# A change to a kernel

A Trainium2 kernel in raw Bass. Each change is traced through the code before it is run; then its result is given, and at the end why.

## The inputs

From the reference program:

~~~python
kernel_name = 'mk_perceiver_d2_seqx_r4_9baca3'
~~~

The reference program's inputs, by name, type and shape:

~~~text
x: float32 [1, 128, 256]
ctx_1024: float32 [1, 12544, 256]
mask_BxSxS2_bf1: bool [1, 128, 12544]
L0_xattn_Wq: float32 [256, 256]
L0_xattn_Wkv: float32 [256, 512]
L0_xattn_Wo: float32 [256, 256]
L0_attn_Wq: float32 [256, 768]
L0_attn_Wk: float32 [256, 768]
L0_attn_Wv: float32 [256, 1536]
L0_attn_Wg: float32 [256, 1536]
L0_attn_Wo: float32 [1536, 256]
L0_attn_conv_q: float32 [768, 4]
L0_attn_conv_k: float32 [768, 4]
L0_attn_conv_v: float32 [1536, 4]
L0_attn_Wgk: float32 [256, 12]
L0_attn_Wb: float32 [256, 12]
L0_attn_b_b: float32 [12]
L0_attn_A_log: float32 [12]
L0_attn_dt_bias: float32 [12]
L0_attn_g_norm_weight: float32 [128]
L0_ffn_router_w: float32 [8, 256]
L0_ffn_router_b: float32 [8]
L0_ffn_expert_w: float32 [8, 256, 256]
L0_ffn_expert_b: float32 [8, 256]
L1_xattn_Wq: float32 [256, 256]
L1_xattn_bq: float32 [256]
L1_xattn_Wk: float32 [256, 256]
L1_xattn_bk: float32 [256]
L1_xattn_Wv: float32 [256, 256]
L1_xattn_bv: float32 [256]
L1_attn_Wqkv: float32 [768, 256]
L1_attn_Wout: float32 [256, 256]
L1_attn_Wgate: float32 [256, 256]
L1_attn_bgate: float32 [256]
L1_attn_decay_param: float32 [16]
L1_ffn_Wg: float32 [256, 8]
L1_ffn_bg: float32 [8]
L1_ffn_We: float32 [8, 256, 256]
L1_ffn_be: float32 [8, 256]
~~~

## The kernel

This version passes the check below. Parts that the changes do not touch are left out, as marked.

~~~python
from contextlib import ExitStack
import concourse.bass as bass
from concourse import mybir
F32 = mybir.dt.float32
BF16 = mybir.dt.bfloat16
U8 = mybir.dt.uint8
ALU = mybir.AluOpType
ACT = mybir.ActivationFunctionType
AX = mybir.AxisListType
P = 128
D = 256
DC = D // P
# ... lines 13 to 40 left out
GH = 4
# ... lines 42 to 44 left out
E = 8
HL, DL = 16, 16
def build(nc, a, out):
# ... lines 48 to 50 left out
    def S(name):
        if name not in sems:
            sems[name] = nc.alloc_semaphore(name)
        return sems[name]
# ... lines 55 to 64 left out
    def nth(name):
        counts[name] = counts.get(name, 0) + 1
        return counts[name]
    def bc(ap, axis, shape):
        return ap.unsqueeze(axis).to_broadcast(shape)
    def wcols(w, c=DC):
        return w.rearrange("(c p) n -> p c n", c=c)
    def sb(st, name, shape, dt=F32):
        return st.enter_context(nc.sbuf_tensor(name, shape, dt))
# ... lines 74 to 79 left out
    with ctx:
        psum = ctx.enter_context(nc.psum_tensor("bank", [P, 8, 512], F32))
        bank = [psum[:, i, :] for i in range(8)]
        bankb = [b.bitcast(BF16) for b in bank]
        keep = ctx.enter_context(ExitStack())
        xres = sb(keep, "xres", [P, D])
        ident = sb(keep, "ident", [P, P])
# ... lines 87 to 93 left out
        stats = sb(keep, "stats", [P, 6])
        mv = sb(keep, "mv", [P, 2])
        rstd = sb(keep, "rstd", [P, 1])
        xn = sb(keep, "xn", [P, D])
        hT = sb(keep, "hT", [P, DC, P])
        def ln_dve(dve, tag):
            dve.bn_stats(stats[:], xres[:]).then_inc(S(tag + "_stats"), 1)
            dve.wait_ge(S(tag + "_stats"), nth(tag + "_stats"))
            dve.bn_aggr(mv[:], stats[:]).then_inc(S(tag + "_var"), 1)
            dve.wait_ge(S(tag + "_var"), nth(tag + "_var"))
            dve.wait_ge(S(tag + "_rstd"), 2)
            dve.tensor_scalar(xn[:], xres[:], mv[:, 0:1], rstd[:, 0:1], ALU.subtract, ALU.mult).then_inc(S(tag + "_xn"), 1)
            dve.wait_ge(S(tag + "_xn"), nth(tag + "_xn"))
# ... lines 107 to 117 left out
        def spin(pe, b, n):
            for _ in range(n):
                pe.matmul(bank[b][:, 0:P], ident[:], ident[:], start=True, stop=True)
# ... lines 121 to 317 left out
        with nc.Block() as block:
# ... lines 319 to 420 left out
            def _(pe):
# ... lines 422 to 510 left out
                def step(c, s, n, plan=PE0):
# ... lines 512 to 532 left out
            def _(dve):
# ... lines 534 to 570 left out
                def rescale(c, s):
                    dve.wait_ge(S("acc0"), 4 * c + 1)
                    dve.wait_ge(S("f0"), c + 1)
                    dve.tensor_tensor(acc0[:], acc0[:], bc(f0[:, s, :], 2, [P, H0, D0 + 1]), ALU.mult).then_inc(S("acc0"), 1)
                    for half in range(2):
                        dve.wait_ge(S("acc0"), 4 * c + 2 + half)
                        dve.tensor_tensor(acc0[:, :, D0], acc0[:, :, D0], den0[:, s, :, half],
                                          ALU.add).then_inc(S("acc0"), 1)
                    dve.wait_ge(S("ob0"), c + 1)
                    dve.tensor_tensor(acc0[:, :, 0:D0], acc0[:, :, 0:D0],
                                      bank[OB][:, 0:D].rearrange("p (h d) -> p h d", h=H0),
                                      ALU.add).then_inc(S("acc0"), 1)
                def penalty(c, s, n):
# ... lines 584 to 586 left out
                    dve.tensor_scalar(pen0[:], mask0[:, s], MASKED, -MASKED, ALU.mult,
                                      ALU.add).then_inc(S("pen0"), 1)
# ... lines 589 to 607 left out
                def step(c, s, n):
# ... lines 609 to 619 left out
                def last(c, s, n):
# ... lines 621 to 628 left out
            def _(act):
                first_scalar(act)
                def side(op, c, s, n):
# ... lines 632 to 639 left out
                    elif op[0] == "W":
                        act.wait_ge(S("WT1_psum"), 1)
                        act.copy(WTq[:].rearrange("p k o -> p (k o)"), bank[OB]).then_inc(S("WT1"), 1)
# ... lines 643 to 670 left out
                    elif op[0] == "F":
                        act.wait_ge(S("dm0"), c + 1)
                        act.activation(f0[:, s, :], dm0[:, s, :], ACT.Exp).then_inc(S("f0"), 1)
                def exps(c, s, half, h):
# ... lines 675 to 678 left out
                def take_exps(t):
                    act.wait_ge(S("pt0"), t + 1)
                    act.wait_ge(S("pv0"), CT * (NCH - 1))
                    act.copy(pT0[:, t].rearrange("p h q -> p (h q)"), bank[SX[t % 4]][:]).then_inc(S("pTa0"), 1)
                def read_out(c):
                    act.wait_ge(S("pv0"), CT * (c + 1))
                    act.wait_ge(S("acc0"), 4 * c + 1)
                    act.copy(ots0[:], bank[OT][:, 0:H0 // 2 * P]).then_inc(S("ots0"), 1)
                for op in ACT0[1:5] + ("W0",) + ACT0[5:]:
                    side(op, 0, 0, 0)
                def step(c, s, n):
# ... lines 690 to 697 left out
                def last(c, s, n):
# ... lines 699 to 748 left out
        def b4(i):
            return bank[i][:].rearrange("p (h t) -> p h t", h=GH)
# ... lines 751 to 755 left out
        with nc.Block() as block:
# ... lines 757 to 764 left out
            def _(pool):
# ... lines 766 to 770 left out
                def add_taps(g):
# ... lines 772 to 774 left out
                    pool.tensor_tensor(c, t[3], t[2], ALU.add).then_inc(S("tapsum"), 1)
                    pool.wait_ge(S("tapsum"), nth("tapsum"))
                    pool.tensor_tensor(c, c, t[1], ALU.add).then_inc(S("tapsum"), 1)
                    pool.wait_ge(S("tapsum"), nth("tapsum"))
                    pool.tensor_tensor(c, c, t[0], ALU.add).then_inc(S("convp"), 1)
# ... lines 780 to 786 left out
                pool.tensor_tensor(DT[:], Ec[:], bc(tri[:], 1, [P, NH, P]), ALU.mult).then_inc(S("DT"), 1)
# ... lines 788 to 792 left out
                pool.tensor_tensor(sg[:], sg[:], bc(gnw[:], 1, [P, NH, DV]), ALU.mult).then_inc(S("sgw"), 1)
# ... lines 794 to 797 left out
            def _(dve):
# ... lines 799 to 802 left out
                dve.reciprocal(rd0[:], rd0[:]).then_inc(S("o0step"), 1)
# ... lines 804 to 807 left out
                dve.tensor_tensor(o3, acc0[:, :, 0:D0], bc(rd0[:], 2, [P, H0, D0]), ALU.mult).then_inc(S("o0"), 1)
                dve.wait_ge(S("o0"), nth("o0"))
                dve.wait_ge(S("x1_psum"), 1)
                dve.tensor_tensor(xres[:], xres[:], bank[6][:, 0:D], ALU.add).then_inc(S("x1"), 1)
# ... lines 812 to 814 left out
                dve.tensor_tensor(gz[:], bank[7][:, 0:2 * NH], gbias[:], ALU.add).then_inc(S("gstep"), 1)
# ... lines 816 to 825 left out
                dve.tensor_scalar(ge[:], ge[:], 1.0, None, ALU.add).then_inc(S("ge1"), 1)
                dve.wait_ge(S("ge1"), nth("ge1"))
                dve.reciprocal(beta[:], ge[:, NH:]).then_inc(S("beta"), 1)
                dve.wait_ge(S("beta"), nth("beta"))
                dve.wait_ge(S("softplus"), 1)
                dve.tensor_tensor(gp[:], gp[:], ge[:, 0:NH], ALU.add).then_inc(S("gstep"), 1)
# ... lines 832 to 835 left out
                dve.tensor_tensor(R[:], bc(tri[:], 1, [P, NH, P]), bc(gk[:], 2, [P, NH, P]), ALU.mult).then_inc(S("R"), 1)
# ... lines 837 to 852 left out
                dve.tensor_scalar(nk[:], bank[ZB[0]][:, 0:NH], 1e-6, None, ALU.add).then_inc(S("nk"), 1)
                dve.wait_ge(S("nk"), 1)
                dve.reciprocal(ck[:], nk[:]).then_inc(S("ck"), 1)
                dve.wait_ge(S("ck"), 1)
                dve.tensor_tensor(ck[:], ck[:], beta[:], ALU.mult).then_inc(S("ck"), 1)
                for g in range(NG):
# ... lines 859 to 862 left out
                    dve.tensor_tensor(U[:, hb(g)], AT[:, hb(g)], bc(level[:, 0], 1, [P, GH, P]), ALU.mult).then_inc(S("Ustep"), 1)
                    dve.wait_ge(S("Ustep"), g + 1)
                    dve.tensor_tensor(U[:, hb(g)], U[:, hb(g)], bc(ident[:], 1, [P, GH, P]), ALU.add).then_inc(S("U1"), 1)
                    dve.wait_ge(S("U1"), g + 1)
                    dve.transpose(X[:, hb(g)], U[:, hb(g)]).then_inc(S("X1"), 1)
                def values_rows(g):
                    dve.wait_ge(S("vT"), g + 1)
                    dve.tensor_tensor(vt[:, hb(g)], b4(SIDE[g]), bc(rk[:, hb(g)], 2, [P, GH, P]), ALU.mult).then_inc(S("vt"), 1)
# ... lines 871 to 873 left out
                for n in range(1, NL + 1):
                    for g in range(NG):
# ... lines 876 to 879 left out
                        dve.tensor_tensor(Z[:, hb(g)], b4(ZB[g]), bc(level[:, n], 1, [P, GH, P]), ALU.mult).then_inc(S("Z"), 1)
                    if n == NL:
                        query_rows(2)
                    for g in range(NG):
                        dve.wait_ge(S("XZ"), NG * (n - 1) + g + 1)
                        if n < NL:
                            if n == 1:
                                dve.wait_ge(S("X1"), g + 1)
                            dve.tensor_tensor(X[:, hb(g)], X[:, hb(g)], b4(XB[g]), ALU.subtract).then_inc(S("X"), 1)
                        else:
                            dve.wait_ge(S("U"), NG * (NL - 2) + g + 1)
                            dve.tensor_tensor(U[:, hb(g)], U[:, hb(g)], b4(XB[g]), ALU.subtract).then_inc(S("U5"), 1)
                    if n == 3:
                        dve.wait_ge(S("n2q"), 1)
                        dve.tensor_scalar(tq[:], bank[SIDE[0]][:, 0:NH], 1e-6, DV * LN_EPS * DK, ALU.add, ALU.mult).then_inc(S("tq"), 1)
# ... lines 895 to 901 left out
                for g in range(NG):
                    dve.wait_ge(S("dmm"), g + 1)
                    dve.wait_ge(S("w"), g + 1)
                    dve.tensor_tensor(w[HALF:, hb(g)], w[HALF:, hb(g)], b4(ZB[g])[HALF:], ALU.subtract).then_inc(S("dl"), 1)
                dve.wait_ge(S("sgw"), 1)
                dve.wait_ge(S("tq"), 1)
                def normalised(g):
                    dve.wait_ge(S("og"), g + 1)
                    dve.wait_ge(S("rms"), g + 1)
                    dve.tensor_tensor(oh[:, hb(g)], oh[:, hb(g)], bc(ss[:, hb(g)], 2, [P, GH, DV]), ALU.mult).then_inc(S("on"), 1)
                for g in range(NG):
                    dve.wait_ge(S("osq"), g + 1)
                    dve.tensor_reduce(ss[:, hb(g)], Z[:, hb(g)], AX.X, ALU.add).then_inc(S("ss"), 1)
                    dve.wait_ge(S("ss"), 2 * g + 1)
                    dve.tensor_tensor(ss[:, hb(g)], ss[:, hb(g)], tq[:, hb(g)], ALU.add).then_inc(S("ss"), 1)
                    dve.tensor_tensor(oh[:, hb(g)], b4(XB[g]), sg[:, hb(g)], ALU.mult).then_inc(S("og"), 1)
# ... lines 918 to 921 left out
                dve.tensor_tensor(xres[:], xres[:], bank[SIDE[0]][:, 0:D], ALU.add).then_inc(S("x2"), 1)
                dve.wait_ge(S("x2"), nth("x2"))
            @block.scalar
            def _(act):
# ... lines 926 to 933 left out
                def keep_rows(g):
                    b0, n = GROUPS[g]
                    act.wait_ge(S("cproj"), g + 1)
                    act.copy(xpad[:, b0:b0 + n, TAPS - 1:], b4(GBANK[g])[:, 0:n]).then_inc(S("qcopy"), 1)
# ... lines 938 to 952 left out
                def gate(g):
                    act.wait_ge(S("gproj"), g + 1)
                    act.activation(sg[:, hb(g)], b4(SIDE[g]), ACT.Silu).then_inc(S("sg"), 1)
# ... lines 956 to 966 left out
                act.copy(oT0[:].rearrange("p k t -> p (k t)"), bank[7][:, 0:D]).then_inc(S("o0T"), 1)
# ... lines 968 to 971 left out
                act.activation(nA[:], nA[:], ACT.Exp).then_inc(S("nA"), 1)
                act.wait_ge(S("ge_in"), 1)
                act.activation(ge[:], ge[:], ACT.Exp).then_inc(S("ge"), 1)
# ... lines 975 to 986 left out
                for g in range(NG):
                    act.wait_ge(S("dsum"), g + 1)
                    act.activation(Ek[:, hb(g)], b4(DB[g]), ACT.Exp).then_inc(S("Ek"), 1)
# ... lines 990 to 1020 left out
                for g in range(NG):
                    act.wait_ge(S("wmm"), g + 1)
                    act.copy(w[:, hb(g)], b4(XB[g])).then_inc(S("w"), 1)
                for g in range(NG):
                    act.wait_ge(S("zmm"), g + 1)
                    act.copy(Z[HALF:, hb(g)], b4(ZB[g])[HALF:]).then_inc(S("z"), 1)
                for g in range(NG):
                    act.wait_ge(S("omm"), g + 1)
                    act.activation(Z[:, hb(g)], b4(XB[g]), ACT.Square).then_inc(S("osq"), 1)
                def expert(i):
                    act.wait_ge(S("e0T_psum"), i + 1)
                    act.copy(eT0[:, :, i, :], bank[EBANK[i]][:].rearrange("p (k o) -> p k o", k=DC)).then_inc(S("e0T"), 1)
                for i in range(4):
                    expert(i)
                for g in range(NG):
                    act.wait_ge(S("oT_psum"), g + 1)
                    act.copy(oT[:, hb(g)], b4(ZB[g])).then_inc(S("oT"), 1)
# ... lines 1038 to 1043 left out
            def _(pe):
# ... lines 1045 to 1051 left out
                def project(g):
                    b0, n = GROUPS[g]
                    for j in range(n):
                        b = b0 + j
                        for k in range(DC):
                            ins = pe.matmul(bank[GBANK[g]][:, j * P:(j + 1) * P], Wc[:, k, b * P:(b + 1) * P], hT[:, k, :],
                                            start=(k == 0), stop=(k == DC - 1))
                    ins.then_inc(S("cproj"), 1)
                def gate(g):
                    for k in range(DC):
                        ins = pe.matmul(bank[SIDE[g]][:], hT[:, k, :], Wg[:, k, g * 512:(g + 1) * 512],
# ... lines 1063 to 1091 left out
                spin(pe, 4, 2)
                pe.wait_ge(S("o0"), 1)
                for k in range(DC):
                    ins = pe.transpose(bank[7][:, k * P:(k + 1) * P], o0[:, k * P:(k + 1) * P], ident[:])
# ... lines 1096 to 1104 left out
                spin(pe, 3, 2)
                pe.wait_ge(S("ln1_hT"), 1)
                pe.wait_ge(S("gw_in"), 16 * GW_LOADS)
                for k in range(DC):
                    ins = pe.matmul(bank[7][:, 0:2 * NH], hT[:, k, :], Wgb[:, k, :], start=(k == 0), stop=(k == DC - 1))
# ... lines 1110 to 1122 left out
                spin(pe, 2, 5)
# ... lines 1124 to 1199 left out
                def expert(i):
                    if i in (2, 3, 7):
                        pe.wait_ge(S("e0T"), EFREED[i])
                    if EBANK[i] in XB and i < 7:
                        pe.wait_ge(S("og"), XB.index(EBANK[i]) + 1)
                    for k in range(DC):
                        for c in range(DC):
                            ins = pe.transpose(bank[EBANK[i]][:, (k * DC + c) * P:(k * DC + c + 1) * P],
                                               ew[:, i * DC + c, k * P:(k + 1) * P], ident[:])
                    ins.then_inc(S("e0T_psum"), 1)
                pe.wait_ge(S("ew0_in"), 16)
                for i in range(4):
                    expert(i)
                for g in range(NG):
                    pe.wait_ge(S("on"), g + 1)
                    heads(g, ZB[g], lambda h: oh[:, h], None, "oT_psum", True)
                    if g == 0:
                        expert(4)
                        expert(5)
                    if g:
                        into_rows(g - 1)
                into_rows(NG - 1)
                expert(6)
                expert(7)
# ... lines 1224 to 1230 stand in the diff
            rw = sb(mo, "rw" + tag, [E, D])
            rb = sb(mo, "rb" + tag, [P, E])
            eb = sb(mo, "eb" + tag, [E, D])
            order = sb(mo, "order" + tag, [P, E])
            lg = sb(mo, "lg" + tag, [P, E])
            lx = sb(mo, "lx" + tag, [P, E])
            best = sb(mo, "best" + tag, [P, 1])
            pick = sb(mo, "pick" + tag, [P, E])
            eq = sb(mo, "eq" + tag, [P, E])
            chosen = sb(mo, "chosen" + tag, [P, E])
# ... lines 1241 to 1246 stand in the diff
                if last:
                    pe.wait_ge(S(n("eT")), 2 * g + 2)
# ... lines 1249 to 1254 stand in the diff
                if router_rows:
                    sp.dma_start(rw[:], router).then_inc(S(n("rw_in")), 16)
                else:
                    sp.dma_start(rwT[:], wcols(router)).then_inc(S(n("rw_in")), 16)
                sp.dma_start(rb[:], router_bias.partition_broadcast(P)).then_inc(S(n("rb_in")), 16)
                sp.dma_start(eb[:], expert_bias).then_inc(S(n("eb_in")), 16)
                if loads:
                    loads(sp)
                if last:
                    sp.wait_ge(S(n("x")), 1)
                    sp.dma_start(out.rearrange("b q d -> (b q) d"), xres[:]).then_inc(S("out"), 16)
                    sp.wait_ge(S("out"), 16)
            def mixture_gpsimd(pool):
                for e in range(E):
                    pool.memset(order[:, e:e + 1], float(E - e)).then_inc(S(n("order")), 1)
                ln_pool(pool, n("ln"))
                if clears:
                    clears(pool)
            def mixture_tensor(pe):
                if last:
                    pe.wait_ge(S(n("eT")), 5)
                spin(pe, 3 if last else 7, 6 if last else 3)
                ln_pe(pe, n("ln"), 0)
                spin(pe, 3 if last else 7, 2)
                pe.wait_ge(S(n("rw_in")), 16)
                if router_rows:
                    for k in range(DC):
                        ins = pe.transpose(bank[1][:, k * E:(k + 1) * E], rw[:, k * P:(k + 1) * P], ident[0:E, 0:E])
                    ins.then_inc(S(n("rwT_psum")), 1)
                    pe.wait_ge(S(n("rwT")), 1)
                pe.wait_ge(S(n("ln_hT")), 1)
                if last:
                    pe.wait_ge(S(n("eT")), E)
# ... lines 1288 to 1300 stand in the diff
                    act.copy(rwT[:].rearrange("p k e -> p (k e)"), bank[1][:, 0:DC * E]).then_inc(S(n("rwT")), 1)
                ln_act(act, n("ln"), 0)
                act.wait_ge(S(n("shifted")), 1)
                act.activation(ex[:], lx[:], ACT.Exp).then_inc(S(n("ex")), 1)
# ... lines 1305 to 1314 stand in the diff
                dve.tensor_scalar(lx[:], lg[:], best[:, 0:1], None, ALU.subtract).then_inc(S(n("shifted")), 1)
                dve.wait_ge(S(n("shifted")), nth(n("shifted")))
                dve.wait_ge(S(n("order")), E)
                for r in range(top):
                    if r:
                        dve.scalar_tensor_tensor(out=lg[:], in0=pick[:], scalar=LOWEST, in1=lg[:], op0=ALU.mult,
                                                     op1=ALU.add).then_inc(S(n("step")), 1)
                        dve.wait_ge(S(n("step")), nth(n("step")))
                        dve.tensor_reduce(best[:], lg[:], AX.X, ALU.max).then_inc(S(n("step")), 1)
                        dve.wait_ge(S(n("step")), nth(n("step")))
                    dve.tensor_scalar(eq[:], lg[:], best[:, 0:1], None, ALU.is_ge).then_inc(S(n("step")), 1)
                    dve.wait_ge(S(n("step")), nth(n("step")))
                    dve.tensor_tensor(eq[:], eq[:], order[:], ALU.mult).then_inc(S(n("step")), 1)
                    dve.wait_ge(S(n("step")), nth(n("step")))
                    dve.tensor_reduce(best[:], eq[:], AX.X, ALU.max).then_inc(S(n("step")), 1)
                    dve.wait_ge(S(n("step")), nth(n("step")))
                    dve.tensor_scalar(pick[:], eq[:], best[:, 0:1], None, ALU.is_ge).then_inc(S(n("step")), 1)
                    dve.wait_ge(S(n("step")), nth(n("step")))
                    if r:
                        dve.tensor_tensor(chosen[:], chosen[:], pick[:], ALU.add).then_inc(S(n("step")), 1)
                        dve.wait_ge(S(n("step")), nth(n("step")))
                    else:
                        dve.tensor_copy(chosen[:], pick[:]).then_inc(S(n("step")), 1)
                        dve.wait_ge(S(n("step")), nth(n("step")))
                dve.wait_ge(S(n("ex")), 1)
                dve.tensor_tensor(wt[:], ex[:], chosen[:], ALU.mult).then_inc(S(n("step")), 1)
                dve.wait_ge(S(n("step")), nth(n("step")))
                dve.tensor_reduce(total[:], ex[:] if top == 1 else wt[:], AX.X, ALU.add).then_inc(S(n("step")), 1)
                dve.wait_ge(S(n("step")), nth(n("step")))
# ... lines 1344 to 1358 stand in the diff
        QAT = DC * 10 * P
        OAT = QAT + H1 * P
        lT = home[:, 0:QAT].rearrange("p (k b o) -> p k b o", k=DC, b=10)
        qrows = home[0:KONES, QAT:OAT].bitcast(BF16).rearrange("r (s h q) -> r s h q", s=2, h=H1)
        ots1 = home[:, OAT:OAT + GH * P]
        o1 = home[:, OAT + GH * P:OAT + GH * P + D]
        blk16 = home[:, OAT + GH * P + D:OAT + GH * P + D + P]
        qf = home[:, OAT + GH * P + D + P:OAT + GH * P + 2 * D + P].rearrange("p (b q) -> p b q", b=DC)
        q3 = home[:, OAT + GH * P + 2 * D + P:OAT + GH * P + 2 * D + P + 3 * DC * P // 2].bitcast(BF16).rearrange(
            "p (t b q) -> p t b q", t=3, b=DC)
        dec = sb(lw, "dec", [P, DC])
        bg = sb(lw, "bg", [P, DC])
        xb = ExitStack()
        acc1 = sb(xb, "acc1", [P, H1, D1 + 1])
# ... lines 1373 to 1391 left out
        def gather(sp, c, half):
            for part in range(GPARTS):
                heads = slice(part * H1 // GPARTS, (part + 1) * H1 // GPARTS)
# ... lines 1395 to 1401 left out
        def l1_loads(sp):
# ... lines 1403 to 1406 left out
            for c in range(DC):
                sp.dma_start(dec[:, c:c + 1], dp[c].unsqueeze(1).to_broadcast([HL // DC, DL]).unsqueeze(2)
# ... lines 1409 to 1433 left out
        moe0 = experts("moe0", a["L0_ffn_router_w"], True, a["L0_ffn_router_b"], a["L0_ffn_expert_b"], 1, False,
# ... lines 1435 to 1469 left out
        def second_sync(sp):
# ... lines 1471 to 1475 left out
            def late_weights(sp, part):
                if part == 0:
# ... lines 1478 to 1514 left out
        def second_gpsimd(pool):
            def maximum(c):
# ... lines 1517 to 1523 left out
                pool.tensor_tensor(neg1[:], neg1[:], n31[:, 0, 0:H1], ALU.subtract).then_inc(S("maxstep1"), 1)
# ... lines 1525 to 1527 left out
                pool.tensor_tensor(n31[:, 2, 0:H1], neg1[:], n31[:, 1, 0:H1], ALU.subtract).then_inc(S("n31"), 1)
                if some(c - 1):
                    pool.wait_ge(S("f1"), c - 1)
                pool.tensor_tensor(dm1[:, s], run1[:, 1 - s], run1[:, s], ALU.subtract).then_inc(S("dm1"), 1)
            def rescale(c):
                pool.wait_ge(S("acc1"), 2 * c + 1)
                pool.wait_ge(S("f1"), c + 1)
                pool.tensor_tensor(acc1[:], acc1[:], bc(f1[:, c % 2, :], 2, [P, H1, D1 + 1]), ALU.mult).then_inc(S("acc1"), 1)
            def block_mask():
                pool.memset(blk16[:], 1.0).then_inc(S("blk16"), 1)
                pool.wait_ge(S("blk16"), nth("blk16"))
                v = blk16[:].rearrange("p (b u) -> p b u", u=DL)
                pool.affine_select(out=v, in_=v, compare_op=ALU.is_ge, fill=0.0, base=0,
                                              pattern=[[-DL, P // DL], [0, DL]], channel_multiplier=1).then_inc(S("blk16"), 1)
                pool.wait_ge(S("blk16"), nth("blk16"))
                pool.affine_select(out=v, in_=v, compare_op=ALU.is_ge, fill=0.0, base=DL - 1,
                                              pattern=[[DL, P // DL], [0, DL]], channel_multiplier=-1).then_inc(S("blk16"), 1)
# ... lines 1545 to 1561 left out
        def second_tensor(pe):
# ... lines 1563 to 1659 left out
            def pick_rows(i):
                pe.wait_ge(S("lT"), (0, 0, 1, 2)[i])
# ... lines 1662 to 1670 left out
            pe.wait_ge(S("lT"), len(LB))
            for n, op in enumerate(PRO1):
# ... lines 1673 to 1682 left out
                elif n > len(PRO1) - 5:
                    spin(pe, 6, 2)
# ... lines 1685 to 1702 left out
        def second_vector(dve):
            def query():
                dve.wait_ge(S("q1_psum"), 1)
                for b in range(DC):
                    dve.tensor_scalar(qf[:, b], bank[5][:, b * P:(b + 1) * P], b1[:, 0, b:b + 1], S1,
                                                ALU.add, ALU.mult).then_inc(S("qf"), 1)
# ... lines 1709 to 1711 left out
                dve.tensor_tensor(qf[:], qf[:], q3[:, 0], ALU.subtract).then_inc(S("qf"), 1)
# ... lines 1713 to 1715 left out
                dve.tensor_tensor(q3[:, 2], qf[:], q3[:, 1], ALU.subtract).then_inc(S("q3"), 1)
# ... lines 1717 to 1734 left out
            def add_values(c):
                dve.wait_ge(S("acc1"), 2 * c + 2)
                dve.wait_ge(S("ob1"), c + 1)
                dve.tensor_tensor(acc1[:], acc1[:],
                                  bank[sm_bank(("R", c, 0))].rearrange("p (h d) -> p h d", h=H1)[:, :, 0:D1 + 1],
                                  ALU.add).then_inc(S("acc1"), 1)
# ... lines 1741 to 1747 left out
            ln_dve(dve, "ln2")
            dve.wait_ge(S("bv1_in"), 16)
            dve.tensor_tensor(xres[:], xres[:], bv1[:], ALU.add).then_inc(S("x3"), 1)
# ... lines 1751 to 1763 left out
        def second_scalar(act):
            def rows_of_maximum(c):
                act.wait_ge(S("mt1"), c + 1)
                act.copy(n3T1[:, c % 2, :], bankb[sm_bank(("M", c, 0))][0:3 * HP, 0:P]).then_inc(S("n3T1"), 1)
                act.wait_ge(S("dm1"), c + 1)
                act.activation(f1[:, c % 2, :], dm1[:, c % 2, :], ACT.Exp).then_inc(S("f1"), 1)
            def softmax(c, u):
# ... lines 1771 to 1774 left out
                act.activation(p1[:, g % PR, :], bank[ST1[g % 3]][:], ACT.Exp).then_inc(S("exp1"), 1)
            ln_act(act, "ln2", 4)
            for i, b in enumerate(LB):
                act.wait_ge(S("lT_psum"), i + 1)
                act.copy(lT[:, :, 2 * i:2 * i + 2, :], bank[b][:].rearrange("p (k c o) -> p k c o", k=DC, c=2)
                         ).then_inc(S("lT"), 1)
            for i in range(NPICK):
                act.wait_ge(S("qpick_psum"), i + 1)
                act.copy(qrows[0:KROWS, 0].rearrange("r (b l) q -> r l b q", b=DC)[:, 2 * i:2 * i + 2],
                         bank[PBANK[i]][0:KROWS].rearrange("r (l b q) -> r l b q", l=2, b=DC)).then_inc(S("qpicked"), 1)
            def take_late(i):
# ... lines 1786 to 1788 left out
                act.copy(v1late[:, i, 0:H1 * (D1 + 1)].rearrange("p (h d) -> p h d", h=H1)[:, :, 0:D1],
# ... lines 1790 to 1793 left out
            act.activation(dec[:], dec[:], ACT.Exp, scale=-1.0).then_inc(S("edec"), 1)
# ... lines 1795 to 1803 left out
                            for u in (4 * t + 2 * k + 4, 4 * t + 2 * k + 5):
                                if u < UNITS:
                                    softmax(c, u)
                                elif c + 1 < NCH:
                                    softmax(c + 1, u - UNITS)
                        for kind, d, h in plan1(c, t, k):
                            if kind == "M":
                                rows_of_maximum(d)
        moe0[0].close()
        l1.close()
        la = ExitStack()
        eT1 = sb(la, "eT1", [P, DC, E, D])
        qkv = sb(la, "qkv", [P, 6, P])
        ng = sb(la, "ng", [P, 4, P])
# ... lines 1818 to 1830 stand in the diff
            dve.wait_ge(S("lstep"), nth("lstep"))
            o3 = o1[:].rearrange("p (h d) -> p h d", h=H1)
            dve.tensor_tensor(o3, acc1[:, :, 0:D1], bc(rd1[:], 2, [P, H1, D1]), ALU.mult).then_inc(S("lstep"), 1)
            dve.wait_ge(S("lstep"), nth("lstep"))
            dve.tensor_tensor(xres[:], xres[:], o1[:], ALU.add).then_inc(S("lstep"), 1)
            dve.wait_ge(S("lstep"), nth("lstep"))
            ln_dve(dve, "ln3")
            dve.wait_ge(S("edec"), 1)
            dve.tensor_scalar(dec[:], dec[:], 1.0, None, ALU.add).then_inc(S("decstep"), 1)
            dve.wait_ge(S("decstep"), nth("decstep"))
            dve.reciprocal(dec[:], dec[:]).then_inc(S("decstep"), 1)
# ... lines 1842 to 1893 stand in the diff
            act.wait_ge(S("gate_psum"), 1)
            for c in range(DC):
                act.activation(gl[:, c], bank[6][:, c * P:(c + 1) * P], ACT.Sigmoid,
                               bias=bg[:, c:c + 1]).then_inc(S("gate"), 1)
# ... lines 1898 to 1903 stand in the diff
                for k in range(DC):
                    for c in range(DC):
# ... lines 1906 to 1947 stand in the diff
                moe0[1](sp)
                second_sync(sp)
                sp.wait_ge(S("ln3_xn"), 1)
                moe1[1](sp)
            @block.gpsimd
            def _(pool):
                moe0[2](pool)
                second_gpsimd(pool)
                linear_gpsimd(pool)
                moe1[2](pool)
            @block.tensor
            def _(pe):
                moe0[3](pe)
                second_tensor(pe)
                linear_tensor(pe)
                moe1[3](pe)
            @block.scalar
            def _(act):
# ... lines 1966 to 1968 left out
                moe1[4](act)
            @block.vector
            def _(dve):
# ... lines 1972 to 1974 left out
                moe1[5](dve)
        moe1[0].close()
        la.close()
# ... lines 1978 to 1996 left out
~~~

## The check

Each version is built for the chip and then run in the instruction-level simulator with its race detector on. The run must end, and the outputs must be finite and agree with the reference within bounds. A version can fail by a data race, a semaphore race, a deadlock, NaN or inf, wrong values, a read of memory that it has not written, or a refusal by the build. The simulator fills memory that was never written with NaN and refuses most reads of bytes that still belong to an earlier tile. The race detector takes semaphore waits and drains, with what follows from them, as order. Queue order serves between TensorE's matmuls and transposes, except in the row-tile case below; on another engine it does not order a compute instruction's write after an earlier compute instruction's read, whatever the distance. It also counts as data races, when nothing orders them, two engines on one PSUM bank and 32-partition quadrant, reads included; two matmuls from different row tiles of one tiling mode into one bank and quadrant; and two Pool instructions in which different Q7 cores both read or both write the same 16 partitions, the cores being counted from each operand's start partition. A wait on an engine's compute instruction covers its earlier compute instructions. Most reads of SBUF or PSUM bytes last written under another tensor's name are refused, padding included.

## Change 1, to the kernel above

~~~diff
--- before.py
+++ after.py
@@ -1224,7 +1224,7 @@
         gd.close()
         xa.close()
         gw.close()
-        def experts(tag, router, router_rows, router_bias, expert_bias, top, last, loads=None, clears=None, turned=None):
+        def experts(tag, router, router_rows, router_bias, expert_bias, top, last, loads=None, clears=None, turned=None, x=xres):
             mo = ExitStack()
             eT = turned
             rwT = sb(mo, "rwT" + tag, [P, DC, E])
@@ -1241,6 +1241,7 @@
             ex = sb(mo, "ex" + tag, [P, E])
             total = sb(mo, "total" + tag, [P, 1])
             wt = sb(mo, "wt" + tag, [P, E])
+            wr = sb(mo, "wr" + tag, [P, E])
             wtT = rw[:, 0:P]
             n = lambda name: tag + name
             def product(pe, g):
@@ -1249,6 +1250,13 @@
                 b = (5, 6, 7, 0)[g]
                 for k in range(DC):
                     ins = pe.matmul(bank[b][:], hT[:, k, :], eT[:, k, 2 * g:2 * g + 2].rearrange("p e o -> p (e o)"),
+                                    start=(k == 0), stop=(k == DC - 1))
+                ins.then_inc(S(n("y")), 1)
+            def y_psum(e):
+                return bank[(5, 5, 6, 6, 7, 7, 0, 1)[e]][:, e % 2 * D:(e % 2 + 1) * D]
+            def single_product(pe, e):
+                for k in range(DC):
+                    ins = pe.matmul(y_psum(e), hT[:, k, :], eT[:, k, e, :],
                                     start=(k == 0), stop=(k == DC - 1))
                 ins.then_inc(S(n("y")), 1)
             def mixture_sync(sp):
@@ -1288,13 +1296,15 @@
                 for k in range(DC):
                     ins = pe.matmul(bank[2][:, 0:E], hT[:, k, :], rwT[:, k, :], start=(k == 0), stop=(k == DC - 1))
                 ins.then_inc(S(n("logits_psum")), 1)
-                for g in range(E // 2):
+                for g in range(E // 2 - 1):
                     product(pe, g)
                 pe.wait_ge(S(n("wt")), 1)
                 pe.transpose(bank[1][0:E, 0:P], wt[:], ident[:]).then_inc(S(n("wtT_psum")), 1)
+                single_product(pe, E - 2)
                 pe.wait_ge(S(n("wtT")), 1)
                 pe.wait_ge(S(n("eb_in")), 16)
                 pe.matmul(bank[2][:, 0:D], wtT[:], eb[:], start=True, stop=True).then_inc(S(n("bias_psum")), 1)
+                single_product(pe, E - 1)
             def mixture_scalar(act):
                 if router_rows:
                     act.wait_ge(S(n("rwT_psum")), 1)
@@ -1305,10 +1315,18 @@
                 act.wait_ge(S(n("wtT_psum")), 1)
                 act.copy(wtT[:], bank[1][0:E, 0:P]).then_inc(S(n("wtT")), 1)
             def mixture_vector(dve):
-                ln_dve(dve, n("ln"))
+                dve.bn_stats(stats[:], x[:]).then_inc(S(n("ln_stats")), 1)
+                dve.wait_ge(S(n("ln_stats")), 1)
+                dve.bn_aggr(mv[:], stats[:]).then_inc(S(n("ln_var")), 1)
+                dve.wait_ge(S(n("ln_var")), 1)
+                dve.tensor_scalar(xn[:], x[:], mv[:, 0:1], None, ALU.subtract).then_inc(S(n("ln_xn")), 1)
+                if x is not xres:
+                    dve.tensor_copy(xres[:], x[:]).then_inc(S(n("x_copy")), 1)
                 dve.wait_ge(S(n("rb_in")), 16)
+                dve.wait_ge(S(n("ln_rstd")), 2)
                 dve.wait_ge(S(n("logits_psum")), 1)
-                dve.tensor_tensor(lg[:], bank[2][:, 0:E], rb[:], ALU.add).then_inc(S(n("step")), 1)
+                dve.scalar_tensor_tensor(out=lg[:], in0=bank[2][:, 0:E], scalar=rstd[:, 0:1], in1=rb[:], op0=ALU.mult,
+                                         op1=ALU.add).then_inc(S(n("step")), 1)
                 dve.wait_ge(S(n("step")), nth(n("step")))
                 dve.tensor_reduce(best[:], lg[:], AX.X, ALU.max).then_inc(S(n("step")), 1)
                 dve.wait_ge(S(n("step")), nth(n("step")))
@@ -1344,15 +1362,23 @@
                 dve.reciprocal(total[:], total[:]).then_inc(S(n("step")), 1)
                 dve.wait_ge(S(n("step")), nth(n("step")))
                 dve.tensor_scalar(wt[:], wt[:], total[:, 0:1], None, ALU.mult).then_inc(S(n("wt")), 1)
-                dve.wait_ge(S(n("wt")), nth(n("wt")))
+                dve.wait_ge(S(n("wt")), 1)
+                dve.tensor_scalar(wr[:], wt[:], rstd[:, 0:1], None, ALU.mult).then_inc(S(n("wr")), 1)
+                dve.wait_ge(S(n("wr")), 1)
+                if x is not xres:
+                    dve.wait_ge(S(n("x_copy")), 1)
                 for e in range(E):
-                    dve.wait_ge(S(n("y")), e // 2 + 1)
-                    dve.scalar_tensor_tensor(out=xres[:], in0=bank[(5, 6, 7, 0)[e // 2]][:, (e % 2) * D:(e % 2 + 1) * D],
-                                                 scalar=wt[:, e:e + 1], in1=xres[:], op0=ALU.mult, op1=ALU.add).then_inc(S(n("step")), 1)
-                    dve.wait_ge(S(n("step")), nth(n("step")))
-                dve.wait_ge(S(n("bias_psum")), 1)
-                dve.tensor_tensor(xres[:], xres[:], bank[2][:, 0:D], ALU.add).then_inc(S(n("x")), 1)
-                dve.wait_ge(S(n("x")), nth(n("x")))
+                    if e == E - 1:
+                        dve.wait_ge(S(n("bias_psum")), 1)
+                        dve.tensor_tensor(xres[:], xres[:], bank[2][:, 0:D], ALU.add).then_inc(S(n("step")), 1)
+                        dve.wait_ge(S(n("step")), nth(n("step")))
+                    dve.wait_ge(S(n("y")), e // 2 + 1 + e // (E - 1))
+                    dve.scalar_tensor_tensor(out=xres[:], in0=y_psum(e),
+                                                 scalar=wr[:, e:e + 1], in1=xres[:], op0=ALU.mult, op1=ALU.add
+                                                 ).then_inc(S(n("step" if e < E - 1 else "x")), 1)
+                    if e < E - 1:
+                        dve.wait_ge(S(n("step")), nth(n("step")))
+                dve.wait_ge(S(n("x")), 1)
             return mo, mixture_sync, mixture_gpsimd, mixture_tensor, mixture_scalar, mixture_vector
         lw = ExitStack()
         lraw = sb(lw, "lraw", [P, 10, D])
@@ -1818,13 +1844,16 @@
         kvp = sb(la, "kvp", [P, DC, P])
         scan = sb(la, "scan", [P, 4, P])
         qs = sb(la, "qs", [P, DC, P])
-        rden = sb(la, "rden", [P, DC, P])
+        den = sb(la, "den", [P, HL])
+        rden = sb(la, "rden", [P, D])
         ol = sb(la, "ol", [P, DC, P])
         gl = sb(la, "gl", [P, DC, P])
         spare = sb(la, "spare", [P, 1])
         EB = (0, 1, 2, 7)
         def linear_gpsimd(pool):
             ln_pool(pool, "ln3")
+        def two_blocks(i):
+            return bank[i][:, 0:D].rearrange("p (c t) -> p c t", c=DC)
         def linear_vector(dve):
             dve.wait_ge(S("acc1"), 2 * NCH + 1)
             dve.reciprocal(rd1[:], acc1[:, :, D1]).then_inc(S("lstep"), 1)
@@ -1842,52 +1871,58 @@
             dve.wait_ge(S("decstep"), nth("decstep"))
             dve.tensor_scalar(dec[:], dec[:], 1e-8, None, ALU.max).then_inc(S("dec"), 1)
             dve.wait_ge(S("dec"), 1)
-            q4 = qkv[:, 0:4]
+            q, k, v = (qkv[:, DC * i:DC * i + DC] for i in range(3))
+            eq, ek = ng[:, 0:DC], ng[:, DC:2 * DC]
             dve.wait_ge(S("qkv_psum"), 1)
-            dve.tensor_scalar(ng[:], b4(3), 0.0, None, ALU.min).then_inc(S("ng"), 1)
-            dve.wait_ge(S("eng"), 1)
-            dve.scalar_tensor_tensor(out=q4, in0=b4(3), scalar=0.0, in1=ng[:], op0=ALU.max,
-                                     op1=ALU.add).then_inc(S("phi"), 1)
+            dve.tensor_scalar(ek, two_blocks(3), 0.0, None, ALU.min).then_inc(S("ng"), 1)
+            dve.wait_ge(S("qkv_psum"), 2)
+            dve.tensor_scalar(eq, two_blocks(4), 0.0, None, ALU.min).then_inc(S("ng"), 1)
+            dve.wait_ge(S("exps"), 1)
+            dve.scalar_tensor_tensor(out=k, in0=two_blocks(3), scalar=0.0, in1=ek, op0=ALU.max, op1=ALU.add).then_inc(S("phi"), 1)
             dve.wait_ge(S("phi"), 1)
             for c in range(DC):
                 d = dec[:, c:c + 1].to_broadcast([P, P])
-                dve.tensor_tensor_scan(scan[:, 2 + c], d, qkv[:, 2 + c], 0.0, ALU.mult, ALU.add).then_inc(S("lstep"), 1)
-                dve.wait_ge(S("lstep"), nth("lstep"))
-                dve.tensor_tensor(qs[:, c], qkv[:, c], scan[:, 2 + c], ALU.mult).then_inc(S("qs"), 1)
+                dve.tensor_tensor_scan(scan[:, 2 + c], d, k[:, c], 0.0, ALU.mult, ALU.add).then_inc(S("kscan"), 1)
+            dve.wait_ge(S("exps"), 2)
+            dve.scalar_tensor_tensor(out=q, in0=two_blocks(4), scalar=0.0, in1=eq, op0=ALU.max, op1=ALU.add).then_inc(S("phi"), 1)
+            dve.wait_ge(S("phi"), 2)
+            dve.wait_ge(S("kscan"), DC)
+            dve.tensor_tensor(qs[:], q, scan[:, 2:4], ALU.mult).then_inc(S("qs"), 1)
             dve.wait_ge(S("vl"), 1)
-            dve.tensor_tensor(kvp[:], qkv[:, 2:4], qkv[:, 4:6], ALU.mult).then_inc(S("lstep"), 1)
+            dve.tensor_tensor(kvp[:], k, v, ALU.mult).then_inc(S("lstep"), 1)
             dve.wait_ge(S("lstep"), nth("lstep"))
+            dve.wait_ge(S("den_psum"), 1)
+            dve.tensor_scalar(den[:], bank[5][:, D:D + HL], 1e-6, None, ALU.max).then_inc(S("lstep"), 1)
+            dve.wait_ge(S("lstep"), nth("lstep"))
+            dve.reciprocal(den[:], den[:]).then_inc(S("rden"), 1)
             for c in range(DC):
                 d = dec[:, c:c + 1].to_broadcast([P, P])
-                dve.tensor_tensor_scan(scan[:, c], d, kvp[:, c], 0.0, ALU.mult, ALU.add).then_inc(S("lstep"), 1)
-                dve.wait_ge(S("lstep"), nth("lstep"))
-            dve.tensor_tensor(ol[:], qkv[:, 0:2], scan[:, 0:2], ALU.mult).then_inc(S("lstep"), 1)
-            dve.wait_ge(S("den_psum"), 1)
-            dve.tensor_scalar(rden[:], bank[5][:, 0:D].rearrange("p (c t) -> p c t", c=DC), 1e-6, None, ALU.max).then_inc(S("lstep"), 1)
-            dve.wait_ge(S("lstep"), nth("lstep") + 1)
-            dve.reciprocal(rden[:], rden[:]).then_inc(S("rden"), 1)
-            dve.wait_ge(S("rden"), nth("rden"))
-            dve.tensor_tensor(ol[:], ol[:], rden[:], ALU.mult).then_inc(S("ol"), 1)
-            dve.wait_ge(S("ol"), nth("ol"))
-            dve.tensor_tensor(kvp[:], ol[:], qkv[:, 4:6], ALU.subtract).then_inc(S("mixstep"), 1)
+                dve.tensor_tensor_scan(scan[:, c], d, kvp[:, c], 0.0, ALU.mult, ALU.add).then_inc(S("vscan"), 1)
+            dve.wait_ge(S("vscan"), DC)
+            dve.tensor_tensor(ol[:], q, scan[:, 0:2], ALU.mult).then_inc(S("lstep"), 1)
+            dve.wait_ge(S("lstep"), nth("lstep"))
+            dve.wait_ge(S("rden_psum"), 1)
+            dve.tensor_tensor(ol[:], ol[:], two_blocks(3), ALU.mult).then_inc(S("ol"), 1)
+            dve.wait_ge(S("ol"), 1)
+            dve.tensor_tensor(kvp[:], ol[:], v, ALU.subtract).then_inc(S("mixstep"), 1)
             dve.wait_ge(S("mixstep"), nth("mixstep"))
             dve.wait_ge(S("gate"), DC)
-            dve.tensor_tensor(kvp[:], kvp[:], gl[:], ALU.mult).then_inc(S("mixstep"), 1)
-            dve.wait_ge(S("mixstep"), nth("mixstep"))
-            dve.tensor_tensor(kvp[:], kvp[:], qkv[:, 4:6], ALU.add).then_inc(S("mixed"), 1)
+            dve.tensor_tensor(kvp[:], kvp[:], gl[:], ALU.mult).then_inc(S("mixed"), 1)
             dve.wait_ge(S("x5_psum"), 1)
-            dve.tensor_tensor(xres[:], xres[:], bank[5][:, 0:D], ALU.add).then_inc(S("x5"), 1)
-            dve.wait_ge(S("x5"), nth("x5"))
         def linear_scalar(act):
             def expert(i):
                 act.wait_ge(S("moe1eT_psum"), i + 1)
                 act.copy(eT1[:, :, i, :], bank[EB[i % 4]][:].rearrange("p (k o) -> p k o", k=DC)).then_inc(S("moe1eT"), 1)
             ln_act(act, "ln3", 0)
             act.wait_ge(S("ng"), 1)
-            act.activation(ng[:], ng[:], ACT.Exp).then_inc(S("eng"), 1)
-            act.wait_ge(S("qkv_psum"), 2)
-            act.copy(qkv[:, 4:6], bank[4][:, 0:D].rearrange("p (c t) -> p c t", c=2)).then_inc(S("vl"), 1)
+            act.activation(ng[:, DC:2 * DC], ng[:, DC:2 * DC], ACT.Exp).then_inc(S("exps"), 1)
+            act.wait_ge(S("ng"), 2)
+            act.activation(ng[:, 0:DC], ng[:, 0:DC], ACT.Exp).then_inc(S("exps"), 1)
+            act.wait_ge(S("qkv_psum"), 3)
+            act.copy(qkv[:, 2 * DC:3 * DC], two_blocks(5)).then_inc(S("vl"), 1)
             expert(0)
+            act.wait_ge(S("rden"), 1)
+            act.copy(rden[:].rearrange("p (h d) -> p h d", h=HL), bc(den[:], 2, [P, HL, DL])).then_inc(S("rden_wide"), 1)
             expert(1)
             act.activation(spare[:], bg[:, 0:1], ACT.Sigmoid)
             expert(2)
@@ -1898,6 +1933,8 @@
             for i in range(3, E):
                 expert(i)
         def linear_tensor(pe):
+            def wout(k):
+                return lT[:, k, 6:8, :].rearrange("p c o -> p (c o)")
             def expert(i):
                 if i >= 4:
                     pe.wait_ge(S("moe1eT"), i - 3)
@@ -1906,42 +1943,51 @@
                         ins = pe.transpose(bank[EB[i % 4]][:, (k * DC + c) * P:(k * DC + c + 1) * P],
                                            ew[:, i * DC + c, k * P:(k + 1) * P], ident[:])
                 ins.then_inc(S("moe1eT_psum"), 1)
-            spin(pe, 6, 9)
+            spin(pe, 6, 17)
             ln_pe(pe, "ln3", 0)
             spin(pe, 6, 2)
             pe.wait_ge(S("ln3_hT"), 1)
-            for b in range(6):
-                o = bank[3][:, b * P:(b + 1) * P] if b < 4 else bank[4][:, (b - 4) * P:(b - 3) * P]
-                for k in range(DC):
-                    ins = pe.matmul(o, lT[:, k, b, :], hT[:, k, :], start=(k == 0), stop=(k == DC - 1))
-                if b in (3, 5):
-                    ins.then_inc(S("qkv_psum"), 1)
+            for i, part in ((3, 1), (4, 0), (5, 2)):
+                for c in range(DC):
+                    for k in range(DC):
+                        ins = pe.matmul(bank[i][:, c * P:(c + 1) * P], lT[:, k, DC * part + c, :], hT[:, k, :],
+                                        start=(k == 0), stop=(k == DC - 1))
+                ins.then_inc(S("qkv_psum"), 1)
             pe.wait_ge(S("moe1ew_in"), 16)
             expert(0)
             expert(1)
-            spin(pe, 6, 7)
-            pe.wait_ge(S("qs"), DC)
-            pe.matmul(bank[5][:, 0:D], blk16[:], qs[:].rearrange("p c t -> p (c t)"), start=True,
-                      stop=True).then_inc(S("den_psum"), 1)
+            spin(pe, 6, 5)
+            pe.wait_ge(S("vl"), 1)
+            pe.wait_ge(S("qs"), 1)
+            for c in range(DC):
+                ins = pe.matmul(bank[5][:, D + c * (HL // DC):D + (c + 1) * (HL // DC)], qs[:, c, :],
+                                blk16[:].rearrange("p (h d) -> p h d", d=DL)[:, :, 0], start=True, stop=True)
+            ins.then_inc(S("den_psum"), 1)
+            pe.matmul(bank[4][:, 0:D], ident[:], xres[:], start=True, stop=False)
+            for k in range(DC):
+                pe.matmul(bank[4][:, 0:D], qkv[:, 2 * DC + k, :], wout(k), start=False, stop=False)
+            pe.wait_ge(S("rden_wide"), 1)
+            for c in range(DC):
+                ins = pe.transpose(bank[3][:, c * P:(c + 1) * P], rden[:, c * P:(c + 1) * P], ident[:])
+            ins.then_inc(S("rden_psum"), 1)
             expert(2)
-            expert(3)
-            spin(pe, 6, 10)
+            spin(pe, 6, 3)
             pe.wait_ge(S("ol"), 1)
             for b in range(DC):
                 for k in range(DC):
                     ins = pe.matmul(bank[6][:, b * P:(b + 1) * P], lT[:, k, 8 + b, :], ol[:, k, :],
                                     start=(k == 0), stop=(k == DC - 1))
             ins.then_inc(S("gate_psum"), 1)
+            expert(3)
             expert(4)
-            expert(5)
             pe.wait_ge(S("mixed"), 1)
             for k in range(DC):
-                ins = pe.matmul(bank[5][:, 0:D], kvp[:, k, :], lT[:, k, 6:8, :].rearrange("p c o -> p (c o)"),
-                                start=(k == 0), stop=(k == DC - 1))
+                ins = pe.matmul(bank[4][:, 0:D], kvp[:, k, :], wout(k), start=False, stop=(k == DC - 1))
             ins.then_inc(S("x5_psum"), 1)
+            expert(5)
             expert(6)
             expert(7)
-        moe1 = experts("moe1", a["L1_ffn_Wg"], False, a["L1_ffn_bg"], a["L1_ffn_be"], 2, True, turned=eT1)
+        moe1 = experts("moe1", a["L1_ffn_Wg"], False, a["L1_ffn_bg"], a["L1_ffn_be"], 2, True, turned=eT1, x=bank[4][:, 0:D])
         with nc.Block() as block:
             @block.sync
             def _(sp):
~~~

### Trace

1. The hunks in diff order.
   - `experts` gains `x=xres`, plus `wr` [P, 8].
   - `y_psum(e)` maps outputs to banks 5,5,6,6,7,7,0,1. `single_product` fills one 256-column half.
   - `mixture_tensor`: three paired products, then e=6 into bank 0 and, after the bias matmul, e=7 into bank 1.
   - `mixture_vector`: the norm is centred only. `rstd` enters at the logits and through `wr`; `x_copy` is new.
   - The bias is added before e=7, whose sum signals `x`.
   - `linear_*`: `den` [P,16], `rden` [P,256]. Key, query and value go to banks 3, 4, 5.
   - In `linear_*` the new semaphores are `exps`, `kscan`, `vscan`, `rden_wide` and `rden_psum`. `eng` and `x5` go.
   - The residual accumulates in bank 4, which moe1 takes as `x`.

2. Is the split norm the same arithmetic? `xn` = x - mean, so logits and expert products lack the factor rstd. The logits use `scalar=rstd[:, 0:1]` before `rb`, and outputs use `wr = wt * rstd`. The bias matmul transposes `wt`, not `wr`, so it stays unscaled. Scaling per token row commutes with the product. `ln_dve` shows no affine term between xn and hT, and the `ln_act` call passes none. The algebra holds.

3. Is `rstd` ready and stable? `dve.wait_ge(S(n("ln_rstd")), 2)` precedes the logits instruction. The next overwrite follows `ln2_var`, which DVE makes after `wait_ge(S(n("x")), 1)`. That wait covers the earlier `wr` read. The literal counts of 1 fit semaphores whose names carry moe0 or moe1.

4. Trips of the output loop. `y` increments are products 0,1,2 giving 1,2,3, single e=6 giving 4, and single e=7 giving 5. Thresholds `e // 2 + 1 + e // (E - 1)` are e=0: 1, e=3: 2, e=6: 4, e=7: 3+1+1=5. They match. Each xres update waits on `step`. At e=7 the bias add comes first with its own wait, and the last update signals `x` once. SP waits for `x` at 1, so output DMA follows the last sum.

5. Banks inside the mixture. Before single e=7, bank 1 holds the `wt` transpose at [0:8, 0:128], which ACT reads. PE passes `wait_ge(S(n("wtT")), 1)` before single e=7 writes bank 1, so ACT and PE do not overlap there. Bank 0 takes e=6 after the `ln_hT` wait. DVE reads bank 0 after y=4 while PE's remaining mixture work is in banks 2 and 1, which are other banks. DVE reads bank 2 after `bias_psum`, and PE has then left it. In moe1, banks 0, 1, 2 and 7 held expert transposes. `pe.wait_ge(S(n("eT")), E)` comes before logits and products, so all ACT copies are over.

6. What does PE do after moe0? DVE may still be reading bank 1 for e=7 when `second_tensor` starts. `ln_act(act, "ln2", 4)` puts that norm in bank 4, and its transpose needs xn, made after moe0's `x`. Whether other transposes go into bank 1 before it stands in lines 1563 to 1659, left out, as are the values of `LB` and `PBANK`. No printed line shows a conflict.

7. Key, query, value projections. Pairs (3,1), (4,0), (5,2) use lT blocks 2-3, 0-1 and 4-5, each ending with a `qkv_psum` increment: 1, 2, 3. DVE reads bank 3 at 1 and bank 4 at 2; ACT reads bank 5 at 3. PE has moved on to the next bank each time. Bank 5 is now written earlier, but attention's accumulated result feeds ln3, whose hT PE awaits, so old readers are finished.

8. Exponentials. DVE writes ng[:, 2:4] (ng=1), then ng[:, 0:2] (ng=2). ACT handles the same order and raises `exps` to 1, 2. DVE waits 1 before key phi and 2 before query phi. `kscan` reaches 2 before `qs` reads scan[:, 2:4]; `phi` is waited at 1 and 2. `vscan` reaches 2 before `ol`. The `lstep` count goes 3 before ln3, then kvp 4, den 5, ol 6; every `nth` wait matches. The in-place reciprocal of den waits for 5.

9. Does the denominator come out right? lhsT is qs[:, c, :] [channel, token] and rhs is column 0 of each 16-wide block of `blk16`, step 16, eight columns. Output [token, 8] lands in bank 5 columns 256+8c. With c=0,1 all 16 are filled. ACT widens to [P,16,16] after `rden` 1. Two 128-column transposes give [channel, token] in bank 3. Head index times 16 plus lane is the channel, so the layout agrees with `ol`. `blk16` writes are Pool work ahead of `ln_pool` for ln3, whose rstd gates ln3_xn, so PE sees them.

10. Reuse of banks 5, 3 and 4. PE waits `vl` 1 before the den matmul, so ACT has left bank 5. It waits `qs` 1, so DVE has finished both phi reads, covering banks 3 and 4. The rden transposes in bank 3 are read after `rden_psum`. The next PE write to bank 3 is moe1's spin, after the `mixed` wait, hence after `ol`. The DVE den read of bank 5 lies before `mixed` too.

11. Does the accumulation in bank 4 survive? `pe.matmul(bank[4][:, 0:D], ident[:], xres[:], start=True, stop=False)` clears that bank's bits. All following starts go to banks 3, 0, 1, 2, 5, 6 and 7. The PSUM page of the Trainium skill limits a start's clearing to the one 2 KiB bank and written quadrants, so the sum stays. The total is xres + v·W + (gate·(ol - v))·W, equal to the old mix. `kvp` is overwritten only after vscan.

12. Could the new order deadlock? ACT: vl, expert 0, rden_wide, experts 1, 2, gate, experts 3 to 7. PE: experts 0, 1, den, wait rden_wide, transposes, expert 2, wait ol, gate product, experts 3, 4, wait mixed, x5, experts 5 to 7. rden needs den_psum, which needs vl and qs. ol needs rden_psum; mixed needs gate, whose ACT step needs only expert 2 and gate_psum. Expert 4 waits for copy 1, expert 5 for 2. No cycle. Bank 7 is written first by expert 3 and again by 7 after copy 4.

13. moe1 reads bank 4 on DVE: `bn_stats`, the subtraction, `tensor_copy`. PE's remaining work is banks 1, 2, 7, 3, 0, 5 and 6, and ACT no longer reads bank 4. DVE passed `x5_psum` before the first read. Each instruction has one PSUM tensor operand, legal on VectorE. The xres overwrite follows PE's identity read because x5_psum covers that earlier PE matmul. `x_copy` is waited before the first accumulation.

14. Memory and leftovers. `wr` adds 32 bytes and `den` 64 per partition; rden keeps its size. All are written before they are read. No printed line waits on `eng` or `x5`; an existing user of the name `exps` in left-out lines cannot be excluded, nor can the semaphore total be formed.

15. Weighing. The riskiest new access is the late DVE read of bank 1 at the end of moe0, of which only the later side is hidden. The riskiest printed one, the bank 4 sum held open across experts and read by moe1, is closed by `dve.wait_ge(S("x5_psum"), 1)` and by no start in that bank in between. Every printed hazard closes, so the forecast is a pass; the remaining doubt is a bank conflict with `second_tensor`.

Verdict before the run: it passes the check (chance of passing: 80 in 100).

### Result

The version passed the check. It also gave the right result on a Trainium2 chip.

## Why change 1 passed

A near version failed with a data race:

~~~text
PsumBankConflict: PSUM bank conflict (core 0): DVE READ(bank) and the earlier PE WRITE(bank) both use PSUM bank 0, partitions 0-31, and nothing orders them: the earlier instruction is PE instruction #1412 and engine DVE is only synchronized with PE instructions through #1409.
Prior Instruction I-5196 :  PE Matmult out=[dt.float32@bank_set+256:[[4096, 128], [1, 256]]] in=[dt.float32@home_set+3840:[[6144, 128], [1, 256]], dt.float32@hT_set+128:[[256, 128], [1, 128]]] start_tensor_calc=False stop_tensor_calc=True tile_size=(128, 128) tile_position=(0, 0)  update:S[moe0y]++1
[cut]
~~~

From that version to this one (the hunks that bear on the fault; 4 others are left out):

~~~diff
--- before.py
+++ after.py
@@ -1253,7 +1253,9 @@
                                     start=(k == 0), stop=(k == DC - 1))
                 ins.then_inc(S(n("y")), 1)
+            def y_psum(e):
+                return bank[(5, 5, 6, 6, 7, 7, 0, 1)[e]][:, e % 2 * D:(e % 2 + 1) * D]
             def single_product(pe, e):
                 for k in range(DC):
-                    ins = pe.matmul(bank[0][:, e % 2 * D:(e % 2 + 1) * D], hT[:, k, :], eT[:, k, e, :],
+                    ins = pe.matmul(y_psum(e), hT[:, k, :], eT[:, k, e, :],
                                     start=(k == 0), stop=(k == DC - 1))
                 ins.then_inc(S(n("y")), 1)
@@ -1372,5 +1374,5 @@
                         dve.wait_ge(S(n("step")), nth(n("step")))
                     dve.wait_ge(S(n("y")), e // 2 + 1 + e // (E - 1))
-                    dve.scalar_tensor_tensor(out=xres[:], in0=bank[(5, 6, 7, 0)[e // 2]][:, (e % 2) * D:(e % 2 + 1) * D],
+                    dve.scalar_tensor_tensor(out=xres[:], in0=y_psum(e),
                                                  scalar=wr[:, e:e + 1], in1=xres[:], op0=ALU.mult, op1=ALU.add
                                                  ).then_inc(S(n("step" if e < E - 1 else "x")), 1)
~~~

The place where this could most easily have broken is the pair of single products at the end of the mixture. `single_product(pe, E - 2)` raises `y` to 4, and DVE then reads output 6 while PE goes on to the bias matmul and `single_product(pe, E - 1)`. Nothing makes PE wait for that DVE read. What keeps it right is `bank[(5, 5, 6, 6, 7, 7, 0, 1)[e]]`: output 6 lies in bank 0 and output 7 in bank 1.

The near version wrote both to `bank[0][:, e % 2 * D:(e % 2 + 1) * D]`. Its message names the PE write at `bank_set+256`, 256 columns wide, updating `moe0y`: output 7 in the upper half of bank 0. DVE was ordered only through #1409, while this write is #1412. Counting back over two matmuls of output 7 and one bias matmul, #1409 is likely output 6's last. The unnamed read is then likely output 6's `scalar_tensor_tensor`. Disjoint columns do not help: the check's rule, and the Trainium skill's PSUM page, forbid two engines on one bank and quadrant unordered.

Bank 1 is safe on its earlier side: ACT reads the transposed weights there, and PE passes `pe.wait_ge(S(n("wtT")), 1)` before output 7. DVE reads output 7 only at `y` 5.

The trace in hindsight. Step 5 decided it: during the DVE read of bank 0 after `y` 4, PE's remaining mixture work is in banks 2 and 1. Step 4 supports it with thresholds 4 for output 6 and 5 for output 7, which recount correctly.



Step 6 rested on left-out lines for what `second_tensor` does with bank 1, and step 14 for an earlier use of `exps` and the semaphore total. The pass settles all three for the check: no bank 1 conflict was reported, no clash of names stopped it, and the build had enough semaphores. The chip's right result is a separate observation. Step 15 ranked the late bank 1 read as riskiest but did not say that sharing bank 0 would have raced.

To carry over. When a paired matmul is split so that the reader starts after its first half, check that the second half goes to another PSUM bank or quadrant, or waits for that read; separate columns of one bank and quadrant are not enough.
